# A change to a kernel

A Trainium2 kernel in Tile. Each change is traced through the code before it is run; then its result is given, and at the end why.

## The inputs

The reference program's inputs, by name, type and shape:

~~~text
L0_attn_x: float32 [1, 2048, 256]
L0_attn_W_qkv: float32 [256, 768]
L0_attn_W_o: float32 [256, 256]
L0_ffn_w_gate_up: float32 [2048, 256]
L0_ffn_w_proj: float32 [256, 1024]
L1_attn_Wq: float32 [256, 256]
L1_attn_bq: float32 [256]
L1_attn_Wk: float32 [256, 256]
L1_attn_bk: float32 [256]
L1_attn_Wv: float32 [256, 256]
L1_attn_bv: float32 [256]
L1_attn_Wo: float32 [256, 256]
L1_attn_bo: float32 [256]
L1_ffn_w_gate: float32 [256, 1024]
L1_ffn_w_up: float32 [256, 1024]
L1_ffn_w_down: float32 [1024, 256]
~~~

## The kernel

This version passes the check below. Lines that stand in the diff are not repeated here, as marked.

~~~python
# ... lines 1 to 4 stand in the diff
from concourse import mybir
from concourse._compat import with_exitstack
from concourse.masks import make_identity
F32 = mybir.dt.float32
BF16 = mybir.dt.bfloat16
AF = mybir.ActivationFunctionType
ALU = mybir.AluOpType
AX = mybir.AxisListType
PSUM = bass.MemoryType.PSUM
P = 128
S = 2048
E = 256
DC = E // P
H = 16
D = E // H
SLOT = 32
G = 4
F = 1024
FC = F // P
CH = 512
NCH = S // CH
T = CH // P
MASK = -1.0e30
RB = D
RM = D + 1
@with_exitstack
def macaron_kernel(ctx: ExitStack, tc: tile.TileContext, a, out):
    nc = tc.nc
    cpool = ctx.enter_context(tc.tile_pool(name="const", bufs=1))
# ... lines 34 to 48 stand in the diff
        nc.sync.dma_start(
            out=x, in_=a["xT"][:, c * CH : (c + 1) * CH].rearrange("(dc p) s -> p dc s", p=P)
        )
# ... lines 52 to 70 stand in the diff
    ones_m = cpool.tile([P, P], F32, name="ones_m")
    nc.vector.memset(ones_m, 1.0)
    half_m = cpool.tile([P, P], BF16, name="half_m")
    nc.vector.memset(half_m, 0.0)
    nc.vector.memset(half_m[0:64, 0:64], 1.0)
    nc.vector.memset(half_m[64:128, 64:128], 1.0)
    eps_ln = cpool.tile([P, 1], F32, name="eps_ln")
    nc.vector.memset(eps_ln, 1e-5)
    eps_rms = cpool.tile([P, 1], F32, name="eps_rms")
# ... lines 80 to 85 stand in the diff
    nc.sync.dma_start(out=base4, in_=a["base4"])
    alibi = cpool.tile([P, H, T * NCH], F32, name="alibi")
    nc.sync.dma_start(out=alibi, in_=a["alibi"])
    jcol = cpool.tile([P, S // P], F32, name="jcol")
    nc.sync.dma_start(out=jcol, in_=a["jcol"])
    cos_t = cpool.tile([P, S // P, D], F32, name="cos_t")
# ... lines 92 to 99 stand in the diff
        aw = qp.tile([P, 512], BF16, tag="aw", name=f"aw{i}")
# ... lines 101 to 107 stand in the diff
        big = qp.tile([P, 512], BF16, tag="big", name=f"big{i}")
        nc.vector.scalar_tensor_tensor(big, sc, 257.0 / 512.0, aw, ALU.mult, ALU.is_lt)
        q = qp.tile([P, 512], BF16, tag="q", name=f"q{i}")
        nc.vector.tensor_tensor(q, big, sg, ALU.mult)
        wh = qp.tile([P, 512], BF16, tag="wh", name=f"wh{i}")
        nc.vector.tensor_tensor(wh, q, sc, ALU.mult)
        df = qp.tile([P, 512], BF16, tag="df", name=f"df{i}")
        nc.vector.tensor_tensor(df, wh, wb, ALU.subtract)
        wq = qp.tile([P, 512], BF16, tag="wq", name=f"wq{i}")
        nc.vector.tensor_tensor(wq, wb, df, ALU.add)
        nc.scalar.copy(dst, wq)
    with tc.tile_pool(name="quant_raw", bufs=4) as rp, tc.tile_pool(name="quant", bufs=2) as qp:
        i = 0
        for n in range(2 * F // 512):
            for dc in range(DC):
                raw = rp.tile([P, 512], F32, tag="raw", name=f"rawg{dc}{n}")
                nc.sync.dma_start(
                    out=raw, in_=a["w_gu0"][dc * P : (dc + 1) * P, n * 512 : (n + 1) * 512]
                )
                quantize(raw, wgu0[:, dc, n * 512 : (n + 1) * 512], qp, i)
                i += 1
        for n in range(FC // 2):
            raw = rp.tile([P, 2, E], F32, tag="raw", name=f"rawp{n}")
            nc.sync.dma_start(
                out=raw,
                in_=a["w_p0"][n * 2 * P : (n + 1) * 2 * P, :].rearrange("(fc p) d -> p fc d", p=P),
            )
            quantize(
                raw.rearrange("p f d -> p (f d)"),
                wp0[:, 2 * n : 2 * n + 2, :].rearrange("p f d -> p (f d)"),
                qp,
                i,
            )
            i += 1
    def load_attn(layer):
        wqkv = wpool.tile([P, DC, 3 * E], F32, tag="wqkv", name=f"wqkv{layer}")
        nc.scalar.dma_start(
            out=wqkv, in_=a[f"w_qkv{layer}"].rearrange("(dc p) f -> p dc f", p=P)
        )
        wo = wpool.tile([P, G, E], F32, tag="wo", name=f"wo{layer}")
# ... lines 148 to 164 stand in the diff
        nc.vector.tensor_tensor(
            xc, x, pm.unsqueeze(1).to_broadcast([P, DC, CH]), ALU.subtract
# ... lines 167 to 184 stand in the diff
                    pg[:, half, :],
                    lhsT=wgu[:, dc, half * F + f * P : half * F + (f + 1) * P],
                    rhs=xn[:, dc, :],
                    start=dc == 0,
# ... lines 189 to 210 stand in the diff
            nc.scalar.activation(sl, pg[:, 0, :], AF.Silu)
            nc.vector.tensor_tensor(h[:, f, :], sl, pg[:, 1, :], ALU.mult)
            sq = hp.tile([P, CH], F32, tag="sq", bufs=3, name=f"sq_{name}_{f}")
            nc.gpsimd.tensor_tensor(sq, h[:, f, :], h[:, f, :], ALU.mult)
            nc.tensor.matmul(pss, lhsT=ones_m, rhs=sq, start=f == 0, stop=f == FC - 1)
# ... lines 216 to 226 stand in the diff
            hr = hp.tile([P, 4, CH], F32, tag="hr", bufs=2, name=f"hr_{name}_{q}")
            for r in range(4):
                pg = gate_up(xn, wgu1, 4 * q + r, f"{name}_{q}{r}")
                sl = hp.tile([P, CH], F32, tag="sl", bufs=3, name=f"sl_{name}_{q}{r}")
                nc.scalar.activation(sl, pg[:, 0, :], AF.Silu)
                nc.vector.tensor_tensor(hr[:, r, :], sl, pg[:, 1, :], ALU.mult)
            ab = hp.tile([P, 4, CH], F32, tag="ab", bufs=2, name=f"ab_{name}_{q}")
            nc.scalar.activation(ab, hr, AF.Abs)
            ge = hp.tile([P, 6, CH], BF16, tag="ge", bufs=2, name=f"ge_{name}_{q}")
            at = 0
            for m in range(3):
                n = 3 - m
                nc.vector.tensor_tensor(
                    ge[:, at : at + n, :],
                    ab[:, m : m + 1, :].to_broadcast([P, n, CH]),
                    ab[:, m + 1 : 4, :],
                    ALU.is_ge,
                )
                at += n
            ct = hp.tile([P, 4, CH], BF16, tag="ct", bufs=2, name=f"ct_{name}_{q}")
            nc.vector.tensor_tensor(ct[:, 0, :], ge[:, 0, :], ge[:, 1, :], ALU.add)
            nc.vector.tensor_tensor(ct[:, 0, :], ct[:, 0, :], ge[:, 2, :], ALU.add)
            nc.vector.tensor_tensor(ct[:, 1, :], ge[:, 0, :], ge[:, 3, :], ALU.subtract)
            nc.vector.tensor_tensor(ct[:, 1, :], ct[:, 1, :], ge[:, 4, :], ALU.subtract)
            nc.vector.tensor_tensor(ct[:, 2:4, :], ge[:, 1:3, :], ge[:, 3:5, :], ALU.add)
            nc.vector.tensor_tensor(ct[:, 2, :], ct[:, 2, :], ge[:, 5, :], ALU.subtract)
            nc.vector.tensor_tensor(ct[:, 3, :], ct[:, 3, :], ge[:, 5, :], ALU.add)
            for r, (bound, op) in enumerate(
                ((2.0, ALU.is_ge), (-1.0, ALU.is_le), (0.0, ALU.is_le), (1.0, ALU.is_le))
            ):
# ... lines 257 to 309 stand in the diff
                                stop=layer == 0 and dc == DC - 1,
# ... lines 311 to 344 stand in the diff
                                qk[:, :, 1 - o :: 2],
# ... lines 346 to 514 stand in the diff
        ) as hp:
            for c in range(NCH):
                one(c, lp, hp, f"{name}_{c}")
# ... lines 518 to 524 stand in the diff
    for c in range(NCH):
        nc.sync.dma_start(
            out=out[:, c * CH : (c + 1) * CH].rearrange("(dc p) s -> p dc s", p=P), in_=xs[c]
# ... lines 528 to 533 stand in the diff
        den[r // SLOT * SLOT + D, r] = 1.0
    base = (np.arange(NCH) * CH + CH // 2).astype(f32)
    p = np.arange(P)[:, None, None]
    off = np.arange(T * NCH)[None, None, :]
    rel = (p + P * (off - (NCH - 1) * T) - CH // 2).astype(f32)
# ... lines 539 to 548 stand in the diff
        "jcol": np.ascontiguousarray(np.arange(S, dtype=f32).reshape(S // P, P).T),
        "cos": by_tile(np.cos(angles)),
        "sin": by_tile(np.sin(angles) * sign),
    }
def _slots(w):
    out = np.zeros((H, SLOT, w.shape[1]), w.dtype)
    out[:, :D] = w.reshape(H, D, -1)
    return out.reshape(H * SLOT, -1)
def kernel(**inputs):
    import concourse.bacc as _bacc
    import concourse.tile as _tile
    from concourse import mybir as _mybir
    from concourse.bass_utils import run_bass_kernel_spmd as _run
    v = {k: np.asarray(x) for k, x in inputs.items()}
    def grouped(w):
        return w.reshape(FC // 4, P, 4, -1).transpose(0, 2, 1, 3).reshape(F, -1)
    arrays = {
        "xT": v["L0_attn_x"][0].T,
        "w_gu0": v["L0_ffn_w_gate_up"].T,
        "w_p0": v["L0_ffn_w_proj"].T,
        "w_qkv0": v["L0_attn_W_qkv"],
        "w_o0": _slots(v["L0_attn_W_o"]),
        "w_gu1": np.concatenate(
            [grouped(v["L1_ffn_w_gate"].T).T, grouped(v["L1_ffn_w_up"].T).T], axis=1
        ),
        "w_d1": grouped(v["L1_ffn_w_down"]),
        "w_qkv1": np.concatenate(
            [v["L1_attn_Wq"].T, v["L1_attn_Wk"].T, v["L1_attn_Wv"].T], axis=1
        ),
        "b_qkv1": np.concatenate([v["L1_attn_bq"], v["L1_attn_bk"], v["L1_attn_bv"]])[None, :],
        "w_o1": _slots(v["L1_attn_Wo"].T),
        "b_o1": v["L1_attn_bo"].reshape(DC, P).T,
    }
    arrays.update(_constants())
    arrays = {f"in_{k}": np.ascontiguousarray(x) for k, x in arrays.items()}
    nc = _bacc.Bacc("TRN2", target_bir_lowering=False, num_devices=1)
    args = {
        k[3:]: nc.dram_tensor(k, x.shape, _mybir.dt.from_np(x.dtype), kind="ExternalInput").ap()
        for k, x in arrays.items()
    }
    out = nc.dram_tensor("out_dram", (E, S), F32, kind="ExternalOutput").ap()
    with _tile.TileContext(nc) as tc:
        macaron_kernel(tc, args, out)
    r = _run(nc, [arrays], core_ids=[0])
    return np.ascontiguousarray(r.results[0]["out_dram"].T)[None]
~~~

## The check

Each version is built for the chip and then run in the instruction-level simulator with its race detector on. The run must end, and the outputs must be finite and agree with the reference within bounds. A version can fail by a data race, a semaphore race, a deadlock, NaN or inf, wrong values, a read of memory that it has not written, or a refusal by the build. The simulator fills memory that was never written with NaN and refuses most reads of bytes that still belong to an earlier tile. Tile gives a tile its slot at its first write; tiles of one tag take their slots in the order in which the code first writes them, while other ready work may be reordered; a deadlock over slots is found when the kernel is built. The race detector takes semaphore waits and drains, with what follows from them, as order. Queue order serves between TensorE's matmuls and transposes, except in the row-tile case below; on another engine it does not order a compute instruction's write after an earlier compute instruction's read, whatever the distance. It also counts as data races, when nothing orders them, two engines on one PSUM bank and 32-partition quadrant, reads included; two matmuls from different row tiles of one tiling mode into one bank and quadrant; and two Pool instructions in which different Q7 cores both read or both write the same 16 partitions, the cores being counted from each operand's start partition. A wait on an engine's compute instruction covers its earlier compute instructions. Most reads of SBUF or PSUM bytes last written under another tensor's name are refused, padding included.

## Change 1, to the kernel above

~~~diff
--- before.py
+++ after.py
@@ -1,4 +1,5 @@
 from contextlib import ExitStack
+import ml_dtypes
 import numpy as np
 import concourse.bass as bass
 import concourse.tile as tile
@@ -34,15 +35,14 @@
     wpool = ctx.enter_context(tc.tile_pool(name="weights", bufs=1))
     xpool = ctx.enter_context(tc.tile_pool(name="x", bufs=1))
     ps2 = ctx.enter_context(tc.tile_pool(name="ps2", bufs=2, space=PSUM))
+    ps3 = ctx.enter_context(tc.tile_pool(name="ps3", bufs=3, space=PSUM))
     ps1 = ctx.enter_context(tc.tile_pool(name="ps1", bufs=1, space=PSUM))
-    def ps_a(name):
-        return ps2.tile([P, 2, CH], F32, tag="a", name=name)
-    def ps_b(name):
-        return ps1.tile([P, 2, CH], F32, tag="b", name=name)
-    def ps_c(name):
-        return ps1.tile([P, CH], F32, tag="c", name=name)
-    def ps_d(name):
-        return ps1.tile([P, CH], F32, tag="d", name=name)
+    def ps_pair(name):
+        return ps2.tile([P, 2, CH], F32, tag="pair", name=name)
+    def ps_one(name):
+        return ps3.tile([P, CH], F32, tag="one", name=name)
+    def ps_acc(name):
+        return ps1.tile([P, CH], F32, tag="acc", name=name)
     xs = []
     for c in range(NCH):
         x = xpool.tile([P, DC, CH], F32, tag=f"x{c}", name=f"x{c}")
@@ -52,19 +52,11 @@
         xs.append(x)
     ident = cpool.tile([P, P], F32, name="ident")
     make_identity(nc, ident)
-    identb = cpool.tile([P, P], BF16, name="identb")
-    nc.vector.tensor_copy(identb, ident)
-    mask_qk = cpool.tile([P, P], BF16, name="mask_qk")
-    nc.gpsimd.memset(mask_qk, 0.0)
+    mask_w = cpool.tile([P, CH], F32, name="mask_w")
+    nc.gpsimd.memset(mask_w, 0.0)
     nc.gpsimd.affine_select(
-        out=mask_qk, in_=mask_qk, compare_op=ALU.is_ge, fill=MASK, base=0,
-        pattern=[[-1, P]], channel_multiplier=1,
-    )
-    mask_kq = cpool.tile([P, P], BF16, name="mask_kq")
-    nc.gpsimd.memset(mask_kq, 0.0)
-    nc.gpsimd.affine_select(
-        out=mask_kq, in_=mask_kq, compare_op=ALU.is_ge, fill=MASK, base=0,
-        pattern=[[1, P]], channel_multiplier=-1,
+        out=mask_w[:, CH - P : CH], in_=mask_w[:, CH - P : CH], compare_op=ALU.is_ge, fill=MASK,
+        base=0, pattern=[[-1, P]], channel_multiplier=1,
     )
     mean_m = cpool.tile([P, P], F32, name="mean_m")
     nc.vector.memset(mean_m, 1.0 / E)
@@ -80,6 +72,10 @@
     nc.vector.memset(eps_rms, float(np.finfo(np.float32).eps))
     den_m = cpool.tile([P, P], F32, name="den_m")
     nc.sync.dma_start(out=den_m, in_=a["den_m"])
+    key_of = cpool.tile([P, P // SLOT, P], BF16, name="key_of")
+    nc.sync.dma_start(out=key_of, in_=a["key_of"])
+    after = cpool.tile([P, P // SLOT, P], BF16, name="after")
+    nc.sync.dma_start(out=after, in_=a["after"])
     slope4 = cpool.tile([P, H], F32, name="slope4")
     nc.sync.dma_start(out=slope4, in_=a["slope4"])
     base4 = cpool.tile([P, NCH, H], F32, name="base4")
@@ -92,8 +88,10 @@
     nc.sync.dma_start(out=cos_t, in_=a["cos"])
     sin_t = cpool.tile([P, S // P, D], F32, name="sin_t")
     nc.sync.dma_start(out=sin_t, in_=a["sin"])
-    wgu0 = wpool.tile([P, DC, 2 * F], F32, name="wgu0")
-    wp0 = wpool.tile([P, FC, E], F32, name="wp0")
+    ffn0_scope = ExitStack()
+    w0pool = ffn0_scope.enter_context(tc.tile_pool(name="weights0", bufs=1, side="right"))
+    wgu0 = w0pool.tile([P, DC, 2 * F], F32, name="wgu0")
+    wp0 = w0pool.tile([P, FC, E], F32, name="wp0")
     def quantize(raw, dst, qp, i):
         wb = qp.tile([P, 512], BF16, tag="wb", name=f"wb{i}")
         nc.vector.tensor_copy(wb, raw)
@@ -101,7 +99,7 @@
         nc.scalar.activation(aw, wb, AF.Abs)
         sg = qp.tile([P, 512], BF16, tag="sg", name=f"sg{i}")
         nc.scalar.activation(sg, wb, AF.Sign)
-        ps = ps_a(f"psq{i}")[:, 0, :]
+        ps = ps_one(f"psq{i}")
         nc.tensor.matmul(ps, lhsT=half_m, rhs=aw, start=True, stop=True)
         sc = qp.tile([P, 512], BF16, tag="sc", name=f"sc{i}")
         nc.vector.tensor_scalar(sc, ps, 1.0 / 64.0, 1e-8, ALU.mult, ALU.max)
@@ -148,17 +146,13 @@
         nc.scalar.dma_start(out=wo, in_=a[f"w_o{layer}"].rearrange("(g p) d -> p g d", p=P))
         return wqkv, wo
     attn_w = {0: load_attn(0)}
-    wgu1 = wpool.tile([P, DC, 2 * F], F32, name="wgu1")
-    nc.gpsimd.dma_start(out=wgu1, in_=a["w_gu1"].rearrange("(dc p) f -> p dc f", p=P))
-    wd1 = wpool.tile([P, FC, E], F32, name="wd1")
-    nc.gpsimd.dma_start(out=wd1, in_=a["w_d1"].rearrange("(fc p) d -> p fc d", p=P))
     b_qkv = wpool.tile([1, 3 * E], F32, name="b_qkv")
     nc.gpsimd.dma_start(out=b_qkv, in_=a["b_qkv1"])
     b_o = wpool.tile([P, DC], F32, name="b_o")
     nc.gpsimd.dma_start(out=b_o, in_=a["b_o1"])
-    def layernorm(c, lp, name, bufs=2):
+    def layernorm_pieces(c, lp, name, bufs=1):
         x = xs[c]
-        pm = ps_d(f"pm_{name}")
+        pm = ps_one(f"pm_{name}")
         for dc in range(DC):
             nc.tensor.matmul(pm, lhsT=mean_m, rhs=x[:, dc, :], start=dc == 0, stop=dc == DC - 1)
         xc = lp.tile([P, DC, CH], F32, tag="xc", bufs=bufs, name=f"xc_{name}")
@@ -167,18 +161,27 @@
         )
         xn = lp.tile([P, DC, CH], F32, tag="xn", bufs=bufs, name=f"xn_{name}")
         nc.scalar.activation(xn, xc, AF.Square)
-        pv = ps_d(f"pv_{name}")
+        yield
+        pv = ps_one(f"pv_{name}")
         for dc in range(DC):
             nc.tensor.matmul(pv, lhsT=mean_m, rhs=xn[:, dc, :], start=dc == 0, stop=dc == DC - 1)
-        sd = lp.tile([P, CH], F32, tag="rd", bufs=bufs, name=f"sd_{name}")
+        sd = lp.tile([P, CH], F32, tag="sd", bufs=bufs, name=f"sd_{name}")
         nc.scalar.activation(sd, pv, AF.Sqrt, bias=eps_ln)
         nc.vector.reciprocal(sd, sd)
         nc.vector.tensor_tensor(
             xn, xc, sd.unsqueeze(1).to_broadcast([P, DC, CH]), ALU.mult
         )
+        yield
         return xn
+    def layernorm(c, lp, name):
+        pieces = layernorm_pieces(c, lp, name, bufs=2)
+        while True:
+            try:
+                next(pieces)
+            except StopIteration as end:
+                return end.value
     def gate_up(xn, wgu, f, name):
-        pg = ps_a(f"pg_{name}")
+        pg = ps_pair(f"pg_{name}")
         for half in range(2):
             for dc in range(DC):
                 nc.tensor.matmul(
@@ -189,22 +192,21 @@
                     stop=dc == DC - 1,
                 )
         return pg
-    def down(h, w, name):
-        po = ps_b(f"po_{name}")
-        for dc in range(DC):
-            for f in range(FC):
-                nc.tensor.matmul(
-                    po[:, dc, :],
-                    lhsT=w[:, f, dc * P : (dc + 1) * P],
-                    rhs=h[:, f, :],
-                    start=f == 0,
-                    stop=f == FC - 1,
-                )
+    def down(h, w, dc, name):
+        po = ps_one(f"po_{name}_{dc}")
+        for f in range(FC):
+            nc.tensor.matmul(
+                po,
+                lhsT=w[:, f, dc * P : (dc + 1) * P],
+                rhs=h[:, f, :],
+                start=f == 0,
+                stop=f == FC - 1,
+            )
         return po
     def ffn0(c, lp, hp, name):
         xn = layernorm(c, lp, name)
         h = hp.tile([P, FC, CH], F32, tag="h", name=f"h_{name}")
-        pss = ps_c(f"pss_{name}")
+        pss = ps_acc(f"pss_{name}")
         for f in range(FC):
             pg = gate_up(xn, wgu0, f, f"{name}_{f}")
             sl = hp.tile([P, CH], F32, tag="sl", bufs=3, name=f"sl_{name}_{f}")
@@ -216,11 +218,15 @@
         inv = hp.tile([P, CH], F32, tag="inv", bufs=2, name=f"inv_{name}")
         nc.scalar.activation(inv, pss, AF.Sqrt, bias=eps_rms, scale=1.0 / F)
         nc.vector.reciprocal(inv, inv)
-        po = down(h, wp0, name)
-        y = hp.tile([P, DC, CH], F32, tag="y", bufs=1, name=f"y_{name}")
-        nc.vector.tensor_tensor(y, po, inv.unsqueeze(1).to_broadcast([P, DC, CH]), ALU.mult)
-        nc.vector.scalar_tensor_tensor(xs[c], y, 0.5, xs[c], ALU.mult, ALU.add)
+        for dc in range(DC):
+            po = down(h, wp0, dc, name)
+            y = hp.tile([P, CH], F32, tag="y", bufs=2, name=f"y_{name}_{dc}")
+            nc.vector.tensor_tensor(y, po, inv, ALU.mult)
+            nc.vector.scalar_tensor_tensor(
+                xs[c][:, dc, :], y, 0.5, xs[c][:, dc, :], ALU.mult, ALU.add
+            )
     def ffn1(c, lp, hp, name):
+        wgu1, wd1 = w1
         xn = layernorm(c, lp, name)
         h = hp.tile([P, FC, CH], F32, tag="h", name=f"h_{name}")
         for q in range(FC // 4):
@@ -257,53 +263,61 @@
                 nc.vector.scalar_tensor_tensor(
                     h[:, 4 * q + r, :], ct[:, r, :], bound, hr[:, r, :], op, ALU.mult
                 )
-        po = down(h, wd1, name)
-        nc.vector.scalar_tensor_tensor(xs[c], po, 0.5, xs[c], ALU.mult, ALU.add)
+        for dc in range(DC):
+            po = down(h, wd1, dc, name)
+            nc.vector.scalar_tensor_tensor(
+                xs[c][:, dc, :], po, 0.5, xs[c][:, dc, :], ALU.mult, ALU.add
+            )
     def attention(layer):
         wqkv, wo = attn_w[layer]
+        VW = D + 1
+        engines = {
+            mybir.EngineType.PE,
+            mybir.EngineType.Activation,
+            mybir.EngineType.DVE,
+            mybir.EngineType.Pool,
+        }
         with ExitStack() as st:
             kv = st.enter_context(tc.tile_pool(name=f"kv{layer}", bufs=1))
             ap = st.enter_context(tc.tile_pool(name=f"at{layer}", bufs=2))
+            st.enter_context(tc.manual_schedule(engines=engines))
             kT = [
                 kv.tile([P, G, CH], F32, tag=f"kT{c}", name=f"kT{layer}_{c}") for c in range(NCH)
             ]
             va = [
-                kv.tile([P, T, H, SLOT], F32, tag=f"va{c}", name=f"va{layer}_{c}")
+                kv.tile([P, T, H * VW + SLOT - VW], F32, tag=f"va{c}", name=f"va{layer}_{c}")
                 for c in range(NCH)
             ]
             qtok = [
-                kv.tile([P, T, 4, SLOT], F32, tag=f"qt{g}", name=f"qt{layer}_{g}")
-                for g in range(G)
+                kv.tile([P, T, H, SLOT], F32, tag=f"qt{i}", name=f"qt{layer}_{i}") for i in range(2)
             ]
             ktok = [kv.tile([P, H, SLOT], F32, tag=f"kt{i}", name=f"kt{layer}_{i}") for i in range(2)]
             for c in range(NCH):
                 nc.gpsimd.memset(va[c], 1.0)
-            for g in range(G):
-                nc.gpsimd.memset(qtok[g], 0.0)
             for i in range(2):
+                nc.gpsimd.memset(qtok[i], 0.0)
                 nc.gpsimd.memset(ktok[i], 0.0)
                 nc.gpsimd.memset(ktok[i][:, :, RM : RM + 1], 1.0)
-            def project(c):
-                xn = layernorm(c, ap, f"a{layer}_{c}", bufs=1)
-                qT = [
-                    ap.tile([P, CH], F32, tag=f"qT{g}", bufs=1, name=f"qT{layer}_{c}_{g}")
-                    for g in range(G)
-                ]
-                for g in range(G):
-                    nc.gpsimd.memset(qtok[g][:, :, :, RM : RM + 1], 0.0)
-                    if layer == 0:
-                        nc.gpsimd.tensor_copy(
-                            qtok[g][:, :, :, RB],
-                            slope4[:, 4 * g : 4 * g + 4].unsqueeze(1).to_broadcast([P, T, 4]),
-                        )
+            qTs = {}
+            qMs = {}
+            yTs = {}
+            def prep(c):
+                xn = yield from layernorm_pieces(c, ap, f"a{layer}_{c}")
+                qt = qtok[c % 2]
+                qT = ap.tile([P, G, CH], F32, tag="qT", bufs=2, name=f"qT{layer}_{c}")
+                qTs[c] = qT
+                nc.gpsimd.memset(qt[:, :, :, RM : RM + 1], 0.0)
+                if layer == 0:
+                    for t in range(T):
+                        nc.gpsimd.tensor_copy(qt[:, t, :, RB], slope4)
                 for t in range(T):
                     tt = c * T + t
                     kt = ktok[tt % 2]
-                    pp = ps_a(f"pp{layer}_{tt}")
-                    for j, (lo, hi) in enumerate(((0, 2 * E), (2 * E, 3 * E))):
+                    def project(lo, hi):
+                        pp = ps_one(f"pp{layer}_{tt}_{lo}")[:, 0 : hi - lo]
                         for dc in range(DC):
                             nc.tensor.matmul(
-                                pp[:, j, 0 : hi - lo],
+                                pp,
                                 lhsT=xn[:, dc, t * P : (t + 1) * P],
                                 rhs=wqkv[:, dc, lo:hi],
                                 start=dc == 0,
@@ -311,34 +325,29 @@
                             )
                         if layer == 1:
                             nc.tensor.matmul(
-                                pp[:, j, 0 : hi - lo],
+                                pp,
                                 lhsT=ones_m[0:1, :],
                                 rhs=b_qkv[:, lo:hi],
                                 start=False,
                                 stop=True,
                             )
-                    nc.scalar.copy(
-                        va[c][:, t, :, 0:D], pp[:, 1, 0:E].rearrange("p (h d) -> p h d", d=D)
-                    )
-                    qk = pp[:, 0, :].rearrange("p (h d) -> p h d", d=D)
+                        return pp
+                    qk = project(0, 2 * E).rearrange("p (h d) -> p h d", d=D)
                     if layer == 0:
                         nc.gpsimd.tensor_copy(
                             kt[:, :, RB], jcol[:, tt : tt + 1].to_broadcast([P, H])
                         )
-                        for g in range(G):
-                            nc.vector.tensor_copy(
-                                qtok[g][:, t, :, 0:D], qk[:, 4 * g : 4 * g + 4, :]
-                            )
+                        nc.scalar.copy(qt[:, t, :, 0:D], qk[:, 0:H, :])
                         nc.scalar.copy(kt[:, :, 0:D], qk[:, H : 2 * H, :])
                     else:
-                        direct = ap.tile([P, 2 * H, D], F32, tag="y", name=f"rc{tt}")
+                        direct = ap.tile([P, 2 * H, D], F32, tag="rc", bufs=1, name=f"rc{tt}")
                         nc.vector.tensor_tensor(
                             direct,
                             qk,
                             cos_t[:, tt, :].unsqueeze(1).to_broadcast([P, 2 * H, D]),
                             ALU.mult,
                         )
-                        turned = ap.tile([P, 2 * H, D], F32, tag="rd", bufs=1, name=f"rs{tt}")
+                        turned = ap.tile([P, 2 * H, D], F32, tag="rs", bufs=1, name=f"rs{tt}")
                         for o in range(2):
                             nc.vector.tensor_tensor(
                                 turned[:, :, o::2],
@@ -346,169 +355,281 @@
                                 sin_t[:, tt, o::2].unsqueeze(1).to_broadcast([P, 2 * H, D // 2]),
                                 ALU.mult,
                             )
-                        for g in range(G):
-                            hs = slice(4 * g, 4 * g + 4)
-                            nc.gpsimd.tensor_tensor(
-                                qtok[g][:, t, :, 0:D], direct[:, hs, :], turned[:, hs, :], ALU.add
-                            )
                         nc.gpsimd.tensor_tensor(
                             kt[:, :, 0:D], direct[:, H:, :], turned[:, H:, :], ALU.add
                         )
-                    pt = ps_b(f"pt{layer}_{tt}").rearrange("p a (g s) -> p a g s", g=G)
+                        nc.gpsimd.tensor_tensor(
+                            qt[:, t, :, 0:D], direct[:, 0:H, :], turned[:, 0:H, :], ALU.add
+                        )
+                    yield
+                    pv = project(2 * E, 3 * E)
+                    nc.scalar.copy(
+                        va[c][:, t, 0 : H * VW].rearrange("p (h d) -> p h d", d=VW)[:, :, 0:D],
+                        pv.rearrange("p (h d) -> p h d", d=D),
+                    )
+                    yield
+                    pt = ps_one(f"ptk{layer}_{tt}").rearrange("p (g s) -> p g s", g=G)
                     for g in range(G):
                         nc.tensor.transpose(
-                            pt[:, 0, g, :],
+                            pt[:, g, :],
                             kt[:, 4 * g : 4 * g + 4, :].rearrange("p h s -> p (h s)"),
                             ident,
                         )
+                    nc.scalar.copy(kT[c][:, :, t * P : (t + 1) * P], pt)
+                    yield
+                    pt = ps_one(f"ptq{layer}_{tt}").rearrange("p (g s) -> p g s", g=G)
                     for g in range(G):
                         nc.tensor.transpose(
-                            pt[:, 1, g, :], qtok[g][:, t].rearrange("p h s -> p (h s)"), ident
-                        )
-                    nc.scalar.copy(kT[c][:, :, t * P : (t + 1) * P], pt[:, 0])
-                    for g in range(G):
-                        nc.vector.tensor_copy(qT[g][:, t * P : (t + 1) * P], pt[:, 1, g, :])
-                return qT
-            def maxima(c, g, qT):
-                mx = ap.tile([P, T, 4, NCH], F32, tag="mx", name=f"mx{layer}_{c}_{g}")
-                for t in range(T):
-                    for kc in range(c + 1):
-                        w = (t + 1) * P if kc == c else CH
-                        for hp in range(2):
-                            pq = ps_b(f"pq{layer}_{c}_{g}_{t}_{kc}_{hp}")
-                            for i in range(2):
-                                r0 = (2 * hp + i) * SLOT
-                                nc.tensor.matmul(
-                                    pq[:, i, 0:w],
-                                    lhsT=qT[g][r0 : r0 + SLOT, t * P : (t + 1) * P],
-                                    rhs=kT[kc][r0 : r0 + SLOT, g, 0:w],
-                                    start=True,
-                                    stop=kc < c,
-                                )
-                            if kc == c:
-                                for i in range(2):
-                                    nc.tensor.matmul(
-                                        pq[:, i, w - P : w],
-                                        lhsT=identb,
-                                        rhs=mask_qk,
-                                        start=False,
-                                        stop=True,
-                                    )
-                            nc.vector.tensor_reduce(
-                                mx[:, t, 2 * hp : 2 * hp + 2, kc : kc + 1],
-                                pq[:, :, 0:w],
-                                AX.X,
-                                ALU.max,
-                            )
-                neg = ap.tile([P, T, 4], F32, tag="neg", name=f"neg{layer}_{c}_{g}")
-                nc.vector.tensor_reduce(neg, mx[:, :, :, 0 : c + 1], AX.X, ALU.max, negate=True)
+                            pt[:, g, :],
+                            qt[:, t, 4 * g : 4 * g + 4, :].rearrange("p h s -> p (h s)"),
+                            ident,
+                        )
+                    nc.scalar.copy(qT[:, :, t * P : (t + 1) * P], pt)
+                    yield
+            mxs = {}
+            def mx_unit(n, t, kc, slots):
+                c, g = divmod(n, G)
+                if n not in mxs:
+                    mxs[n] = ap.tile([P, T, 4, NCH], F32, tag="mx", name=f"mx{layer}_{n}")
+                mx = mxs[n]
+                w = (t + 1) * P if kc == c else CH
+                for hh in slots:
+                    r0 = hh * SLOT
+                    pq = ps_one(f"pq{layer}_{n}_{t}_{kc}_{hh}")[:, 0:w]
+                    nc.tensor.matmul(
+                        pq,
+                        lhsT=qTs[c][r0 : r0 + SLOT, g, t * P : (t + 1) * P],
+                        rhs=kT[kc][r0 : r0 + SLOT, g, 0:w],
+                        start=True,
+                        stop=True,
+                    )
+                    to = mx[:, t, hh, kc : kc + 1]
+                    if kc < c:
+                        nc.vector.tensor_reduce(to, pq, AX.X, ALU.max)
+                    else:
+                        junk = ap.tile(
+                            [P, CH], BF16, tag="junk", bufs=1, name=f"jk{layer}_{n}_{t}_{hh}"
+                        )
+                        nc.vector.tensor_tensor_reduce(
+                            out=junk[:, 0:w],
+                            in0=pq,
+                            in1=mask_w[:, CH - w : CH],
+                            scale=1.0,
+                            scalar=MASK,
+                            op0=ALU.add,
+                            op1=ALU.max,
+                            accum_out=to,
+                        )
+            def mx_end(n):
+                c, g = divmod(n, G)
+                hs = slice(4 * g, 4 * g + 4)
+                qt = qtok[c % 2]
+                neg = ap.tile([P, T, 4], F32, tag="neg", name=f"neg{layer}_{n}")
+                nc.vector.tensor_reduce(
+                    neg, mxs.pop(n)[:, :, :, 0 : c + 1], AX.X, ALU.max, negate=True
+                )
                 if layer == 0:
                     nc.gpsimd.tensor_tensor(
-                        qtok[g][:, :, :, RM],
+                        qt[:, :, hs, RM],
                         neg,
-                        base4[:, c, 4 * g : 4 * g + 4].unsqueeze(1).to_broadcast([P, T, 4]),
+                        base4[:, c, hs].unsqueeze(1).to_broadcast([P, T, 4]),
                         ALU.add,
                     )
-                    nc.gpsimd.memset(qtok[g][:, :, :, RB : RB + 1], 0.0)
+                    nc.gpsimd.memset(qt[:, :, hs, RB : RB + 1], 0.0)
                 else:
-                    nc.gpsimd.tensor_copy(qtok[g][:, :, :, RM], neg)
-                pt = ps_d(f"ptm{layer}_{c}_{g}")
+                    nc.gpsimd.tensor_copy(qt[:, :, hs, RM], neg)
+            def mx_turn(n):
+                c, g = divmod(n, G)
+                pt = ps_one(f"ptm{layer}_{n}")
                 for t in range(T):
                     nc.tensor.transpose(
                         pt[:, t * P : (t + 1) * P],
-                        qtok[g][:, t].rearrange("p h s -> p (h s)"),
+                        qtok[c % 2][:, t, 4 * g : 4 * g + 4, :].rearrange("p h s -> p (h s)"),
                         ident,
                     )
-                qM = ap.tile([P, CH], F32, tag="qM", name=f"qM{layer}_{c}_{g}")
+                qM = ap.tile([P, CH], F32, tag="qM", bufs=3, name=f"qM{layer}_{n}")
                 nc.scalar.copy(qM, pt)
-                return qM
-            def attend(c, g, qM, yT):
-                pav = ps_c(f"pav{layer}_{c}_{g}")
-                last = c * T + T - 1
-                for kb in range(last + 1):
-                    kc, t = divmod(kb, T)
-                    lo = t * P if kc == c else 0
-                    pTs = []
-                    for hp in range(2):
-                        pst = ps_a(f"pst{layer}_{c}_{g}_{kb}_{hp}")
+                qMs[n] = qM
+            def st_pair(n, kb, hp):
+                c, g = divmod(n, G)
+                kc, t = divmod(kb, T)
+                lo = t * P if kc == c else 0
+                ps = ps_pair(f"pst{layer}_{n}_{kb}_{hp}")
+                for i in range(2):
+                    r0 = (2 * hp + i) * SLOT
+                    nc.tensor.matmul(
+                        ps[:, i, lo:CH],
+                        lhsT=kT[kc][r0 : r0 + SLOT, g, t * P : (t + 1) * P],
+                        rhs=qMs[n][r0 : r0 + SLOT, lo:CH],
+                        start=True,
+                        stop=kc < c,
+                    )
+                if kc == c:
+                    for j in range(P // SLOT):
                         for i in range(2):
                             r0 = (2 * hp + i) * SLOT
                             nc.tensor.matmul(
-                                pst[:, i, lo:CH],
-                                lhsT=kT[kc][r0 : r0 + SLOT, g, t * P : (t + 1) * P],
-                                rhs=qM[r0 : r0 + SLOT, lo:CH],
-                                start=True,
-                                stop=kc < c,
+                                ps[:, i, lo : lo + (j + 1) * SLOT],
+                                lhsT=key_of[r0 : r0 + SLOT, j, :],
+                                rhs=after[r0 : r0 + SLOT, j, 0 : (j + 1) * SLOT],
+                                start=False,
+                                stop=j == P // SLOT - 1,
                             )
-                        if kc == c:
-                            for i in range(2):
-                                nc.tensor.matmul(
-                                    pst[:, i, lo : lo + P],
-                                    lhsT=identb,
-                                    rhs=mask_kq,
-                                    start=False,
-                                    stop=True,
-                                )
-                        pT = ap.tile([P, 2, CH], F32, tag="pT", bufs=3, name=f"pT{layer}_{c}_{g}_{kb}_{hp}")
-                        if layer == 0:
-                            off = kb - c * T + (NCH - 1) * T
-                            for i in range(2):
-                                h = 4 * g + 2 * hp + i
-                                nc.scalar.activation(
-                                    pT[:, i, lo:CH],
-                                    pst[:, i, lo:CH],
-                                    AF.Exp,
-                                    bias=alibi[:, h, off : off + 1],
-                                    scale=0.25,
-                                )
-                        else:
-                            nc.scalar.activation(
-                                pT[:, :, lo:CH], pst[:, :, lo:CH], AF.Exp, scale=0.25
-                            )
-                        pTs.append(pT)
-                    for hh in range(4):
-                        nc.tensor.matmul(
-                            pav[hh * SLOT : (hh + 1) * SLOT, lo:CH],
-                            lhsT=va[kc][:, t, 4 * g + hh, :],
-                            rhs=pTs[hh // 2][:, hh % 2, lo:CH],
-                            start=kb == 0,
-                            stop=kb == last,
-                        )
-                y = ap.tile([P, CH], F32, tag="y", name=f"y{layer}_{c}_{g}")
-                nc.scalar.copy(y, pav)
-                pden = ps_d(f"pden{layer}_{c}_{g}")
+                pT = ap.tile([P, 2, CH], F32, tag="pT", bufs=5, name=f"pT{layer}_{n}_{kb}_{hp}")
+                if layer == 0:
+                    off = kb - c * T + (NCH - 1) * T
+                    for i in range(2):
+                        h = 4 * g + 2 * hp + i
+                        nc.scalar.activation(
+                            pT[:, i, lo:CH],
+                            ps[:, i, lo:CH],
+                            AF.Exp,
+                            bias=alibi[:, h, off : off + 1],
+                            scale=0.25,
+                        )
+                else:
+                    nc.scalar.activation(pT[:, :, lo:CH], ps[:, :, lo:CH], AF.Exp, scale=0.25)
+                return pT
+            def av_part(n, kb, pTs, acc, part):
+                c, g = divmod(n, G)
+                kc, t = divmod(kb, T)
+                lo = t * P if kc == c else 0
+                mid = (lo + CH) // 2 if CH - lo > CH // 2 else CH
+                a, b = ((lo, mid), (mid, CH))[part]
+                if a == b:
+                    return
+                for hh in range(4):
+                    v0 = (4 * g + hh) * VW
+                    nc.tensor.matmul(
+                        acc[hh * SLOT : (hh + 1) * SLOT, a:b],
+                        lhsT=va[kc][:, t, v0 : v0 + SLOT],
+                        rhs=pTs[hh // 2][:, hh % 2, a:b],
+                        start=kb == 0 and part == 0,
+                        stop=kb == (c + 1) * T - 1,
+                        skip_group_check=True,
+                    )
+            def sums_end(n, acc):
+                y = ap.tile([P, CH], F32, tag="y", name=f"y{layer}_{n}")
+                nc.scalar.copy(y, acc)
+                return y
+            def divide(n, y):
+                c, g = divmod(n, G)
+                if g == 0:
+                    yTs[c] = ap.tile([P, G, CH], F32, tag="yT", bufs=1, name=f"yT{layer}_{c}")
+                pden = ps_one(f"pden{layer}_{n}")
                 nc.tensor.matmul(pden, lhsT=den_m, rhs=y, start=True, stop=True)
-                rd = ap.tile([P, CH], F32, tag="rd", bufs=1, name=f"rd{layer}_{c}_{g}")
+                rd = ap.tile([P, CH], F32, tag="rd", bufs=1, name=f"rd{layer}_{n}")
                 nc.vector.reciprocal(rd, pden)
-                nc.gpsimd.tensor_tensor(yT[:, g, :], y, rd, ALU.mult)
-            for c in range(NCH):
-                qT = project(c)
-                yT = ap.tile([P, G, CH], F32, tag="yT", bufs=1, name=f"yT{layer}_{c}")
+                nc.gpsimd.tensor_tensor(yTs[c][:, g, :], y, rd, ALU.mult)
+            def output(c, dc):
+                po = ps_one(f"pwo{layer}_{c}_{dc}")
                 for g in range(G):
-                    qM = maxima(c, g, qT)
-                    attend(c, g, qM, yT)
-                po = ps_a(f"pwo{layer}_{c}")
-                for dc in range(DC):
-                    for g in range(G):
-                        nc.tensor.matmul(
-                            po[:, dc, :],
-                            lhsT=wo[:, g, dc * P : (dc + 1) * P],
-                            rhs=yT[:, g, :],
-                            start=g == 0,
-                            stop=g == G - 1,
-                        )
+                    nc.tensor.matmul(
+                        po,
+                        lhsT=wo[:, g, dc * P : (dc + 1) * P],
+                        rhs=yTs[c][:, g, :],
+                        start=g == 0,
+                        stop=g == G - 1,
+                    )
                 if layer == 0:
-                    nc.vector.tensor_tensor(xs[c], po, xs[c], ALU.add)
+                    nc.vector.tensor_tensor(xs[c][:, dc, :], po, xs[c][:, dc, :], ALU.add)
                 else:
-                    for dc in range(DC):
-                        nc.vector.scalar_tensor_tensor(
-                            xs[c][:, dc, :],
-                            po[:, dc, :],
-                            b_o[:, dc : dc + 1],
-                            xs[c][:, dc, :],
-                            ALU.add,
-                            ALU.add,
-                        )
+                    nc.vector.scalar_tensor_tensor(
+                        xs[c][:, dc, :], po, b_o[:, dc : dc + 1], xs[c][:, dc, :], ALU.add, ALU.add
+                    )
+            NG = NCH * G
+            LEAD = 3
+            mx_list = []
+            mx_cum = []
+            for n in range(NG):
+                c = n // G
+                mx_list += [(n, t, kc) for t in range(T) for kc in range(c + 1)]
+                mx_cum.append(len(mx_list))
+            at_list = []
+            at_cum = []
+            for n in range(NG):
+                at_cum.append(len(at_list))
+                at_list += [(n, kb) for kb in range((n // G + 1) * T)]
+            knots = [max(a - LEAD, -1) + 1e-6 * n for n, a in enumerate(at_cum)]
+            def target(i):
+                if i >= knots[-1]:
+                    return mx_cum[-1]
+                return int(np.interp(i, knots, mx_cum))
+            later = []
+            now = [0]
+            def at(steps, fn, *args):
+                later.append((now[0] + steps, fn, args))
+            def run_due(all_of=False):
+                while True:
+                    due = [x for x in later if all_of or x[0] <= now[0]]
+                    if not due:
+                        return
+                    later.remove(due[0])
+                    due[0][1](*due[0][2])
+            prepared = {}
+            def pull(c, k):
+                for _ in range(k):
+                    if c < NCH and c in prepared:
+                        if next(prepared[c], "end") == "end":
+                            del prepared[c]
+                            return
+            pos = [0]
+            def mx_next(slots):
+                n, t, kc = mx_list[pos[0]]
+                while n // G in prepared:
+                    pull(n // G, 1)
+                mx_unit(n, t, kc, slots)
+                if 3 in slots:
+                    pos[0] += 1
+                    if pos[0] == mx_cum[n]:
+                        mx_end(n)
+                        at(1, mx_turn, n)
+            prepared[0] = prep(0)
+            pull(0, 1000)
+            while pos[0] < target(-1):
+                mx_next((0, 1, 2, 3))
+                now[0] += 1
+                run_due()
+            acc = None
+            last = None
+            for i, (n, kb) in enumerate(at_list):
+                c, g = divmod(n, G)
+                if g == 0 and kb == 0 and c + 1 < NCH:
+                    prepared[c + 1] = prep(c + 1)
+                if n not in qMs:
+                    run_due(all_of=True)
+                more = target(i) - pos[0]
+                rate = -(-18 // (3 * (c + 1) * T))
+                pTs = [None, None]
+                pTs[1] = st_pair(n, kb, 1)
+                if more > 0:
+                    mx_next((0, 1))
+                if last:
+                    av_part(*last, 0)
+                pTs[0] = st_pair(n, kb, 0)
+                if more > 0:
+                    mx_next((2, 3))
+                if last:
+                    av_part(*last, 1)
+                    if last[0] != n:
+                        at(1, divide, last[0], sums_end(last[0], last[3]))
+                        if last[0] % G == G - 1:
+                            for dc in range(DC):
+                                at(3 + dc, output, last[0] // G, dc)
+                for _ in range(more - 1):
+                    mx_next((0, 1, 2, 3))
+                run_due()
+                pull(c + 1, rate)
+                if kb == 0:
+                    acc = ps_acc(f"pav{layer}_{n}")
+                last = (n, kb, pTs, acc)
+                now[0] += 1
+            av_part(*last, 0)
+            av_part(*last, 1)
+            divide(last[0], sums_end(last[0], last[3]))
+            run_due(all_of=True)
+            for dc in range(DC):
+                output(NCH - 1, dc)
     def feed_forward(one, name):
         with tc.tile_pool(name=f"ln_{name}", bufs=2) as lp, tc.tile_pool(
             name=f"h_{name}", bufs=2
@@ -518,7 +639,14 @@
     feed_forward(ffn0, "f0")
     attention(0)
     attn_w[1] = load_attn(1)
+    w1pool = ctx.enter_context(tc.tile_pool(name="weights1", bufs=1))
+    wgu1 = w1pool.tile([P, DC, 2 * F], F32, name="wgu1")
+    nc.gpsimd.dma_start(out=wgu1, in_=a["w_gu1"].rearrange("(dc p) f -> p dc f", p=P))
+    wd1 = w1pool.tile([P, FC, E], F32, name="wd1")
+    nc.gpsimd.dma_start(out=wd1, in_=a["w_d1"].rearrange("(fc p) d -> p fc d", p=P))
+    w1 = (wgu1, wd1)
     feed_forward(ffn0, "f1")
+    ffn0_scope.close()
     feed_forward(ffn1, "f2")
     attention(1)
     feed_forward(ffn1, "f3")
@@ -528,6 +656,7 @@
         )
 def _constants():
     f32 = np.float32
+    bf16 = ml_dtypes.bfloat16
     slopes = (2.0 ** (-8.0 / np.arange(1, H + 1))).astype(f32)
     den = np.zeros((P, P), f32)
     for r in range(P):
@@ -539,10 +668,15 @@
     theta = np.power(10000.0, -(np.arange(0, D, 2) / D)).astype(f32).repeat(2)
     angles = np.arange(S, dtype=f32)[:, None] * theta[None, :]
     sign = np.tile(np.array([-1.0, 1.0], f32), D // 2)
+    key = np.arange(P)[:, None] % SLOT + SLOT * np.arange(P // SLOT)[None, :]
+    key_of = (key[:, :, None] == np.arange(P)).astype(bf16)
+    after = np.where(key[:, :, None] > np.arange(P), f32(MASK), f32(0)).astype(bf16)
     def by_tile(v):
         return np.ascontiguousarray(v.reshape(S // P, P, D).transpose(1, 0, 2))
     return {
         "den_m": den,
+        "key_of": key_of,
+        "after": after,
         "slope4": np.tile(4 * slopes, (P, 1)),
         "base4": np.tile((4 * slopes)[None, :] * base[:, None], (P, 1, 1)),
         "alibi": np.ascontiguousarray(slopes[None, :, None] * rel),
~~~

### Trace

1. The hunks, in order.
   - Imports and PSUM: `ml_dtypes` is imported. PSUM tags become `pair` (2 bufs of 2 banks), `one` (3 of 1) and `acc` (1 of 1).
   - Constants: `identb`, `mask_qk` and `mask_kq` go. `mask_w` [128,512] F32 and the DMA-loaded BF16 `key_of` and `after` [128,4,128] arrive.
   - Weights: layer 0 FFN weights move to a right-side pool, and layer 1 FFN weights load after `attention(0)`.
   - Layernorm, `gate_up`, `down` and both FFNs: they use the new tags, with one `po` per `dc`. Layernorm becomes a generator.
   - Attention: it runs under `manual_schedule`. `va` is packed at pitch 17, `qtok` is indexed by chunk parity, maxima use `tensor_tensor_reduce`, the diagonal mask has K=32, AV is split into two parts, and steps are deferred through `later`.
   - Host: `key_of` and `after` are built.

2. PSUM banks: 2×2 + 3×1 + 1 = 8, exactly the 8 banks the Trainium skill gives. Each `[P, CH]` F32 tile is 2048 bytes, one bank.

3. SBUF peak, attention(1), bytes per partition.
   - const: 512+2048+512+512+256+32+32+512+1024+1024+64+256+1024+64+1024+1024 = 9920.
   - weights: 6144+4096+3072+32 = 13344. x: 16384. weights1: 16384+8192 = 24576.
   - kv: kT 32768, va 4×4608 padded = 18432, qtok 16384, ktok 4096, giving 71680.
   - at: xc 4096, xn 4096, sd 2048, qT 16384, rc 2048, rs 2048, mx 512, neg 128, junk 1024, qM 6144, pT 20480, y 4096, yT 8192, rd 2048, giving 73344.
   - Sum: 64224+71680+73344 = 209248. The Trainium skill's SBUF page leaves 224−16, about 208 KiB. It fits with about 3,600 spare.
   - Attention(0) holds weights0 in place of weights1 and lacks rc and rs. Phase f1 holds both weight sets but only about 72 KiB of work tiles. Phase f2 needs about 110 KiB of work after `ffn0_scope.close()`.

4. Does the packed `va` read out of bounds or read unwritten bytes? The width is 16·17+15 = 287. Head 0 reads 0:32, head 7 reads 119:151, and head 15 reads 255:287, the end. `nc.gpsimd.memset(va[c], 1.0)` writes everything first, and the copy overwrites only `[:, :, 0:D]` of each 17. Column 16 of each head stays 1, the denominator. Rows 17 to 31 of each slot now hold the next head's sums, which are finite. `den_m` picks row 16 of the slot, and `_slots` gives `wo` zeros in rows 16 to 31, so those values multiply zero.

5. Does the AV split corrupt accumulation? The start flag is `kb == 0 and part == 0`. At kb=0, lo=0 and mid=256. Part 0 clears the bits of the whole bank in quadrant hh, as the Trainium skill's PSUM page says, and writes 0:256. Part 1 has no start flag, finds its bits clear and overwrites 256:512. All later matmuls add. At lo=128 mid is 320; at lo=256 and lo=384 mid is 512 and part 1 returns. The four `hh` are column tiles in separate quadrants, all with K=128, so there is no row-tile clash.

6. Does the diagonal mask put two row tiles in one bank? For each i, the score matmul and the four mask matmuls all use rows `r0 : r0 + SLOT` and write `ps[:, i, ...]`, one bank per i. TensorE order suffices within one row tile. By values: j=0 adds at keys 0..31 and columns 0:32; j=3 adds at keys 96..127 and columns 0:128; beyond (j+1)·32 no key exceeds the query. The mask is complete. `key_of` and `after` are DMA-written in full under their own names. A later tenant of the bank waits for the Exp's read of it.

7. Maxima. Each `pq` has its own `one` bank and a single row tile, so nothing is shared. On the diagonal, `mask_w[:, CH - w : CH]` for t=0 is columns 384:512, the triangle; for t=3 it is all 512, with zeros and then the triangle. Row p keeps column j where p−j≥0, which is right. The VectorE op has one PSUM input and one SBUF input, both starting at partition 0, within the one-PSUM-input rule. `junk` is BF16 but in SBUF, and `accum_out` is F32. Seed −1e30 with max is correct. All of `mx[..., 0 : c + 1]` is written before `mx_end`: slots (0,1) do not advance `pos`, and slots (2,3) do.

8. Does a unit run before its chunk is prepared? `prepared[c+1]` appears at g=0, kb=0 of chunk c. For c=0 that is i=0, while maxima of n=4 start after knot 3 = 12−3 = 9. `while n // G in prepared` then drains the generator. There are 18 yields; the rate for c=0 is 2, so 16 steps cover them.

9. Is `qM` present when needed? `target(-1)` gives mx_cum[0]=4; the four units run, and `mx_turn(0)` falls due at now=4, before the first `st_pair`. For n=1 the knot is 1.000001, so i=1 is one unit short, i=2 finishes, and the turn runs at i=3, ahead of i=4. For n=15 the same three-step lead holds, and `run_due(all_of=True)` covers a miss.

10. Can a slot deadlock arise with fixed program order? `pT`: two from `last` plus two new = 4 of 5. `pair`: each is read by Exp within `st_pair`, so two suffice. `one`: every tile is consumed before its yield or function end. `acc`: `sums_end` is evaluated eagerly as an argument, before the next `ps_acc` is written. `qM`: current and next, within 3. `yT` bufs=1: outputs run 3 and 4 steps after the group, while the next chunk's first divide comes at least 8 steps later. `qT` and `qtok` of c are last read before attention on chunk c+1 starts, and prep(c+2) is created only then.

11. Does the deferral misplace values? `qtok[c%2]` rows RM and, in layer 0, RB are changed by `mx_end` only after prep(c) has transposed all t; `mx_turn` follows, then prep(c+2) resets them. At the end, `divide(15)` precedes the remaining outputs, and `yTs[3]` was allocated by n=12. `output` touches only `xs[c]`, whose prep is past.

12. Pool operations touch only SBUF and all start at partition 0, so cores keep to their own partitions. The ACT and DVE evacuations are all legal PSUM readers.

13. FFN edits: `pss` holds the only `acc` while `down` uses `one`; `y` and `inv` are both [P, CH]. `w1` is bound before the first `ffn1`. All of this is consistent.

14. Weighing: no fault was met. The riskiest new access is the second AV part writing without a start flag into a shared bank; it closes on `start=kb == 0 and part == 0` in each quadrant. What remains is the builder's acceptance of `manual_schedule` and `tensor_tensor_reduce`, which the printed lines give no ground to doubt. The forecast is a pass.

Verdict before the run: it passes the check (chance of passing: 77 in 100).

### Result

The version passed the check. It also gave the right result on a Trainium2 chip.

## Why change 1 passed

A near version produced NaN or inf:

~~~text
NonfiniteError: dt.float32@pst0_3_0_1_1791_set+512:[[1024, 128], [1, 512]]_acted has 2 nonfinite elements, 0.0030517578125%
~~~

From that version to this one (the hunks that bear on the fault; 2 others are left out):

~~~diff
--- before.py
+++ after.py
@@ -72,4 +73,8 @@
     den_m = cpool.tile([P, P], F32, name="den_m")
     nc.sync.dma_start(out=den_m, in_=a["den_m"])
+    key_of = cpool.tile([P, P // SLOT, P], BF16, name="key_of")
+    nc.sync.dma_start(out=key_of, in_=a["key_of"])
+    after = cpool.tile([P, P // SLOT, P], BF16, name="after")
+    nc.sync.dma_start(out=after, in_=a["after"])
     slope4 = cpool.tile([P, H], F32, name="slope4")
     nc.sync.dma_start(out=slope4, in_=a["slope4"])
@@ -458,6 +463,17 @@
                         rhs=qMs[n][r0 : r0 + SLOT, lo:CH],
                         start=True,
-                        stop=True,
+                        stop=kc < c,
                     )
+                if kc == c:
+                    for j in range(P // SLOT):
+                        for i in range(2):
+                            r0 = (2 * hp + i) * SLOT
+                            nc.tensor.matmul(
+                                ps[:, i, lo : lo + (j + 1) * SLOT],
+                                lhsT=key_of[r0 : r0 + SLOT, j, :],
+                                rhs=after[r0 : r0 + SLOT, j, 0 : (j + 1) * SLOT],
+                                start=False,
+                                stop=j == P // SLOT - 1,
+                            )
                 pT = ap.tile([P, 2, CH], F32, tag="pT", bufs=5, name=f"pT{layer}_{n}_{kb}_{hp}")
                 if layer == 0:
@@ -474,10 +490,4 @@
                 else:
                     nc.scalar.activation(pT[:, :, lo:CH], ps[:, :, lo:CH], AF.Exp, scale=0.25)
-                if kc == c:
-                    nc.gpsimd.affine_select(
-                        out=pT[:, :, lo : lo + P], in_=pT[:, :, lo : lo + P],
-                        compare_op=ALU.is_ge, fill=0.0, base=0,
-                        pattern=[[0, 2], [1, P]], channel_multiplier=-1,
-                    )
                 return pT
             def av_part(n, kb, pTs, acc, part):
@@ -658,8 +669,13 @@
     angles = np.arange(S, dtype=f32)[:, None] * theta[None, :]
     sign = np.tile(np.array([-1.0, 1.0], f32), D // 2)
+    key = np.arange(P)[:, None] % SLOT + SLOT * np.arange(P // SLOT)[None, :]
+    key_of = (key[:, :, None] == np.arange(P)).astype(bf16)
+    after = np.where(key[:, :, None] > np.arange(P), f32(MASK), f32(0)).astype(bf16)
     def by_tile(v):
         return np.ascontiguousarray(v.reshape(S // P, P, D).transpose(1, 0, 2))
     return {
         "den_m": den,
+        "key_of": key_of,
+        "after": after,
         "slope4": np.tile(4 * slopes, (P, 1)),
         "base4": np.tile((4 * slopes)[None, :] * base[:, None], (P, 1, 1)),
~~~

The most fragile place is the Exp on a diagonal block in `st_pair`. The maximum in `mx_unit` covers only keys up to the query, so nothing bounds the score of a later key above it. The line `rhs=after[r0 : r0 + SLOT, j, 0 : (j + 1) * SLOT]`, with `start=False`, adds MASK to those scores in PSUM before `AF.Exp` reads them.

The near version took Exp first and zeroed later keys afterwards with `affine_select`. Its message names `pst0_3_0_1` at `+512`: layer 0, n=3, kb=0, hp=1, second half, so chunk 0 and head 4·3+2·1+1 = 15. That head's slope is 2^(-8/16) ≈ 0.7071. With `base4` and `alibi` combined, key 127 against query 0 gives about 0.7071·127 ≈ 89.8 plus a quarter of the score difference. The float32 exponential overflows above about 88.7, so only the farthest pairs become infinite. The message agrees: 2 of 128·512 = 65536 is 0.0030517578125%.

The deciding rule comes from the message with the code's arithmetic: the run rejects a nonfinite activation result, even one that a later select would replace. The near version on a chip: not run.

The trace in hindsight. The forecast was right, but the near version's risk was not asked about. Step 6 came closest: it showed the added mask complete and in one row tile, and had the Exp read the bank afterwards, yet never asked whether an unmasked later key could overflow Exp. One detail of step 4 is inexact: rows 17 to 31 of a slot hold this head's weights applied to the next head's values, and for head 15, which has no next head, to the ones left by the memset. They are finite and meet zero rows of `wo` either way, so its conclusion stands. The recounts hold: 209248 bytes with about 3,600 spare, 18 yields, knots 9 and 1.000001, and AV splits at 256 and 320. The result settles step 14's doubt about the builder accepting `manual_schedule` and `tensor_tensor_reduce`, and the tight space of step 3.

To carry over. When a causal mask moves relative to an Exp whose subtracted maximum covers only allowed keys, compute the largest exponent of a forbidden key, position bias included. Check that the mask is added before the Exp.
